# Expert feed-forward stage: software pipeline carried across token groups, deeper SBUF ring, configurable PSUM banks and lag

A Trainium2 kernel in raw Bass, reviewed for correctness before it was run.

## The reference

~~~python
import numpy as np
import jax
import jax.numpy as jnp
def _softmax(x, axis=-1):
    return jax.nn.softmax(x, axis=axis)
def _gelu(x):
    return jax.nn.gelu(x, approximate=True)
def _silu(x):
    return jax.nn.silu(x)
def _sigmoid(x):
    return jax.nn.sigmoid(x)
def _layernorm(x, axis=-1, eps=1e-05):
    m = jnp.mean(x, axis=axis, keepdims=True)
    v = jnp.var(x, axis=axis, keepdims=True)
    return (x - m) / jnp.sqrt(v + eps)
def _scatter_add(tgt, idx, src, axis=0):
    return tgt.at[idx].add(src)
def _segment_sum(src, seg, n):
    return jax.ops.segment_sum(src, seg, n)
kernel_name = 'mk_flamingo_gated_d2_seqx_r8_f2ac7b'
def setup_inputs(seed: int=0):
    np.random.seed(seed)
    _w = jnp.asarray
    def _rec_inputs():
        import jax
        import jax.numpy as jnp
        _rk = jax.random.key(seed)
        x = 0.0002417 + 0.9998 * jax.random.normal(jax.random.fold_in(_rk, 1), (64, 128, 128), jnp.float32)
        _lenS = 128 - jax.random.randint(jax.random.fold_in(_rk, 7), (64,), 0, max(1, 128 // 4) + 1, jnp.int32)
        _lenS2 = 77 - jax.random.randint(jax.random.fold_in(_rk, 8), (64,), 0, max(1, 77 // 4) + 1, jnp.int32)
        _ctx_1024P = jax.random.normal(jax.random.fold_in(_rk, 11), (64, 16, 128), jnp.float32)
        _ctx_1024c = jax.random.dirichlet(jax.random.fold_in(_rk, 511), 0.3 * jnp.ones((16,), jnp.float32), (64, 77))
        _ctx_1024t = jnp.einsum('bsk,bkd->bsd', _ctx_1024c, _ctx_1024P)
        _ctx_1024t = _ctx_1024t * jax.lax.rsqrt(jnp.mean(jnp.square(_ctx_1024t)) + 1e-12) * 0.953939
        ctx_1024 = 7.22013e-05 + 1.00017 * (_ctx_1024t + 0.3 * jax.random.normal(jax.random.fold_in(_rk, 611), (64, 77, 128), jnp.float32))
        _g = jax.random.normal(jax.random.fold_in(_rk, 9001), (2, 2), jnp.float32)
        _g = jnp.sign(_g) * jnp.maximum(jnp.abs(_g), 1.0) + (_g == 0) * 1.0
        g_xattn = _g[0]
        g_ffn = _g[1]
        return (x, ctx_1024, g_xattn, g_ffn)
    x, ctx_1024, g_xattn, g_ffn = _rec_inputs()
    def _L0_xattn_setup():
        import jax, jax.numpy as jnp
        import numpy as np
        EMBED = 128
        HEADS = 16
        HEAD_DIM = EMBED // HEADS
        EXP_DIM = 2 * HEAD_DIM
        def _feature_map(x, fm_w, fm_b):
            z = jnp.einsum('nshd,ed->nshe', x, fm_w) + fm_b
            return jnp.concatenate([jnp.exp(z), jnp.exp(-z)], axis=-1)
        key = jax.random.key(seed)
        ks = jax.random.split(key, 7)
        N, S = (4, 256)
        values = jax.random.normal(ks[0], (N, S, EMBED), dtype=jnp.float32)
        keys_ = jax.random.normal(ks[1], (N, S, EMBED), dtype=jnp.float32)
        query = jax.random.normal(ks[2], (N, S, EMBED), dtype=jnp.float32)
        fm_w = jnp.eye(HEAD_DIM, dtype=jnp.float32) + 0.02 * jax.random.normal(ks[3], (HEAD_DIM, HEAD_DIM), dtype=jnp.float32)
        fm_b = 0.02 * jax.random.normal(ks[4], (HEAD_DIM,), dtype=jnp.float32)
        fc_w = jax.random.normal(ks[5], (EMBED, HEADS * EXP_DIM), dtype=jnp.float32) * (1.0 / np.sqrt(HEADS * EXP_DIM))
        fc_b = jnp.zeros((EMBED,), dtype=jnp.float32)
        return {'values': values, 'keys': keys_, 'query': query, 'fm_w': fm_w, 'fm_b': fm_b, 'fc_w': fc_w, 'fc_b': fc_b}
    _L0_xattn_all = _L0_xattn_setup()
    _L0_xattn_in = {k: v for k, v in _L0_xattn_all.items() if k in ('fm_w', 'fm_b', 'fc_w', 'fc_b')}
    del _L0_xattn_all
    def _L0_ffn_setup():
        import jax, jax.numpy as jnp
        import numpy as np
        B, S, H, E, I, MAX_K, A_HID = (2, 256, 128, 8, 336, 6, 50)
        key = jax.random.key(seed)
        ks = jax.random.split(key, 10)
        sc = 0.02
        return {'hidden_states': jax.random.normal(ks[0], (B, S, H), dtype=jnp.float32), 'router_w': jax.random.normal(ks[1], (E, H), dtype=jnp.float32) * sc, 'actor_w1': jax.random.normal(ks[2], (A_HID, H), dtype=jnp.float32) * sc, 'actor_b1': jnp.zeros((A_HID,), dtype=jnp.float32), 'actor_w2': jax.random.normal(ks[3], (MAX_K, A_HID), dtype=jnp.float32) * sc, 'actor_b2': jnp.zeros((MAX_K,), dtype=jnp.float32), 'gate_w': jax.random.normal(ks[4], (E, I, H), dtype=jnp.float32) * sc, 'up_w': jax.random.normal(ks[5], (E, I, H), dtype=jnp.float32) * sc, 'down_w': jax.random.normal(ks[6], (E, H, I), dtype=jnp.float32) * sc}
    _L0_ffn_all = _L0_ffn_setup()
    _L0_ffn_in = {k: v for k, v in _L0_ffn_all.items() if k in ('router_w', 'actor_w1', 'actor_b1', 'actor_w2', 'actor_b2', 'gate_w', 'up_w', 'down_w')}
    del _L0_ffn_all
    def _L1_xattn_setup():
        import jax, jax.numpy as jnp
        import numpy as np
        NUM_HEADS = 16
        MAX_REL = 128
        def _relative_ids(q_len, k_len, max_rel):
            rel = jnp.arange(q_len)[:, None] - jnp.arange(k_len)[None, :]
            return jnp.clip(rel, -max_rel, max_rel) + max_rel
        key = jax.random.key(seed)
        ks = jax.random.split(key, 13)
        B, S, H = (2, 256, 128)
        hd = H // NUM_HEADS
        s = 1.0 / np.sqrt(H)
        inp = {'query': jax.random.normal(ks[0], (B, S, H), jnp.float32), 'key': jax.random.normal(ks[1], (B, S, H), jnp.float32), 'value': jax.random.normal(ks[2], (B, S, H), jnp.float32), 'Wq': jax.random.normal(ks[3], (H, H), jnp.float32) * s, 'bq': jnp.zeros((H,), jnp.float32), 'Wk': jax.random.normal(ks[4], (H, H), jnp.float32) * s, 'bk': jnp.zeros((H,), jnp.float32), 'Wv': jax.random.normal(ks[5], (H, H), jnp.float32) * s, 'bv': jnp.zeros((H,), jnp.float32), 'Wo': jax.random.normal(ks[6], (H, H), jnp.float32) * s, 'bo': jnp.zeros((H,), jnp.float32), 'rel_key_table': jax.random.normal(ks[7], (2 * MAX_REL + 1, hd), jnp.float32), 'rel_value_table': jax.random.normal(ks[8], (2 * MAX_REL + 1, hd), jnp.float32)}
        return inp
    _L1_xattn_all = _L1_xattn_setup()
    _L1_xattn_in = {k: v for k, v in _L1_xattn_all.items() if k in ('Wq', 'bq', 'Wk', 'bk', 'Wv', 'bv', 'Wo', 'bo', 'rel_key_table', 'rel_value_table')}
    del _L1_xattn_all
    def _L1_ffn_setup():
        import jax, jax.numpy as jnp
        import numpy as np
        TOP_K = 2
        key = jax.random.key(seed)
        kx, kg, k1, k2 = jax.random.split(key, 4)
        B, T, D, E, H = (4, 128, 128, 8, 256)
        x = jax.random.normal(kx, (B, T, D), dtype=jnp.float32)
        Wg = jax.random.normal(kg, (D, E), dtype=jnp.float32) * 0.02
        W1 = jax.random.normal(k1, (E, D, H), dtype=jnp.float32) * 0.02
        W2 = jax.random.normal(k2, (E, H, D), dtype=jnp.float32) * 0.02
        return {'x': x, 'Wg': Wg, 'W1': W1, 'W2': W2}
    _L1_ffn_all = _L1_ffn_setup()
    _L1_ffn_in = {k: v for k, v in _L1_ffn_all.items() if k in ('Wg', 'W1', 'W2')}
    del _L1_ffn_all
    return {'x': x, 'ctx_1024': ctx_1024, 'g_xattn': g_xattn, 'g_ffn': g_ffn, 'L0_xattn_fm_w': _L0_xattn_in['fm_w'], 'L0_xattn_fm_b': _L0_xattn_in['fm_b'], 'L0_xattn_fc_w': _L0_xattn_in['fc_w'], 'L0_xattn_fc_b': _L0_xattn_in['fc_b'], 'L0_ffn_router_w': _L0_ffn_in['router_w'], 'L0_ffn_actor_w1': _L0_ffn_in['actor_w1'], 'L0_ffn_actor_b1': _L0_ffn_in['actor_b1'], 'L0_ffn_actor_w2': _L0_ffn_in['actor_w2'], 'L0_ffn_actor_b2': _L0_ffn_in['actor_b2'], 'L0_ffn_gate_w': _L0_ffn_in['gate_w'], 'L0_ffn_up_w': _L0_ffn_in['up_w'], 'L0_ffn_down_w': _L0_ffn_in['down_w'], 'L1_xattn_Wq': _L1_xattn_in['Wq'], 'L1_xattn_bq': _L1_xattn_in['bq'], 'L1_xattn_Wk': _L1_xattn_in['Wk'], 'L1_xattn_bk': _L1_xattn_in['bk'], 'L1_xattn_Wv': _L1_xattn_in['Wv'], 'L1_xattn_bv': _L1_xattn_in['bv'], 'L1_xattn_Wo': _L1_xattn_in['Wo'], 'L1_xattn_bo': _L1_xattn_in['bo'], 'L1_xattn_rel_key_table': _L1_xattn_in['rel_key_table'], 'L1_xattn_rel_value_table': _L1_xattn_in['rel_value_table'], 'L1_ffn_Wg': _L1_ffn_in['Wg'], 'L1_ffn_W1': _L1_ffn_in['W1'], 'L1_ffn_W2': _L1_ffn_in['W2']}
def reference(x, ctx_1024, g_xattn, g_ffn, L0_xattn_fm_w, L0_xattn_fm_b, L0_xattn_fc_w, L0_xattn_fc_b, L0_ffn_router_w, L0_ffn_actor_w1, L0_ffn_actor_b1, L0_ffn_actor_w2, L0_ffn_actor_b2, L0_ffn_gate_w, L0_ffn_up_w, L0_ffn_down_w, L1_xattn_Wq, L1_xattn_bq, L1_xattn_Wk, L1_xattn_bk, L1_xattn_Wv, L1_xattn_bv, L1_xattn_Wo, L1_xattn_bo, L1_xattn_rel_key_table, L1_xattn_rel_value_table, L1_ffn_Wg, L1_ffn_W1, L1_ffn_W2):
    import jax
    import jax.numpy as jnp
    def _L0_xattn_ref(values, keys, query, fm_w, fm_b, fc_w, fc_b):
        import jax, jax.numpy as jnp
        import numpy as np
        EMBED = 128
        HEADS = 16
        HEAD_DIM = EMBED // HEADS
        EXP_DIM = 2 * HEAD_DIM
        def _feature_map(x, fm_w, fm_b):
            z = jnp.einsum('nshd,ed->nshe', x, fm_w) + fm_b
            return jnp.concatenate([jnp.exp(z), jnp.exp(-z)], axis=-1)
        N, S, _ = query.shape
        v = values.reshape(N, -1, HEADS, HEAD_DIM)
        k = keys.reshape(N, -1, HEADS, HEAD_DIM)
        q = query.reshape(N, -1, HEADS, HEAD_DIM)
        v, k, q = (_feature_map(x, fm_w, fm_b) for x in (v, k, q))
        scores = jnp.einsum('nqhd,nkhd->nhqk', q, k) / jnp.sqrt(jnp.float32(EMBED))
        attn = jax.nn.softmax(scores, axis=-1)
        out = jnp.einsum('nhql,nlhd->nqhd', attn, v)
        out = out.reshape(N, S, HEADS * EXP_DIM)
        return out @ fc_w.T + fc_b
    def _L0_ffn_ref(hidden_states, router_w, actor_w1, actor_b1, actor_w2, actor_b2, gate_w, up_w, down_w):
        import jax, jax.numpy as jnp
        import numpy as np
        B, S, H, E, I, MAX_K, A_HID = (2, 256, 128, 8, 336, 6, 50)
        probs = jax.nn.softmax(jnp.einsum('bsh,eh->bse', hidden_states, router_w).astype(jnp.float32), axis=-1)
        a_h = jax.nn.gelu(jnp.einsum('bsh,ah->bsa', hidden_states, actor_w1) + actor_b1)
        actor_logits = jnp.clip(jnp.einsum('bsa,ka->bsk', a_h, actor_w2) + actor_b2, -30.0, 30.0)
        sampled_k = jnp.argmax(actor_logits, axis=-1) + 1
        order = jnp.argsort(-probs, axis=-1)
        rank = jnp.argsort(order, axis=-1)
        mask = rank < sampled_k[..., None]
        scores = jnp.where(mask, probs, 0.0).astype(hidden_states.dtype)
        out = jnp.zeros_like(hidden_states)
        for e in range(E):
            g = jnp.einsum('bsh,ih->bsi', hidden_states, gate_w[e])
            u = jnp.einsum('bsh,ih->bsi', hidden_states, up_w[e])
            y = jnp.einsum('bsi,hi->bsh', jax.nn.silu(g) * u, down_w[e])
            out = out + scores[..., e:e + 1] * y
        return out
    def _L1_xattn_ref(query, key, value, Wq, bq, Wk, bk, Wv, bv, Wo, bo, rel_key_table, rel_value_table):
        import jax, jax.numpy as jnp
        import numpy as np
        NUM_HEADS = 16
        MAX_REL = 128
        def _relative_ids(q_len, k_len, max_rel):
            rel = jnp.arange(q_len)[:, None] - jnp.arange(k_len)[None, :]
            return jnp.clip(rel, -max_rel, max_rel) + max_rel
        B, Sq, H = query.shape
        Sk = key.shape[1]
        nh = NUM_HEADS
        hd = H // nh
        q = (query @ Wq + bq).reshape(B, Sq, nh, hd).transpose(0, 2, 1, 3)
        k = (key @ Wk + bk).reshape(B, Sk, nh, hd).transpose(0, 2, 1, 3)
        v = (value @ Wv + bv).reshape(B, Sk, nh, hd).transpose(0, 2, 1, 3)
        scores = jnp.einsum('bhqd,bhkd->bhqk', q, k)
        ids = _relative_ids(Sq, Sk, MAX_REL)
        rel_k = rel_key_table[ids]
        scores = scores + jnp.einsum('bhqd,qkd->bhqk', q, rel_k)
        scores = scores / jnp.sqrt(jnp.asarray(hd, scores.dtype))
        attn = jax.nn.softmax(scores, axis=-1)
        out = jnp.einsum('bhqk,bhkd->bhqd', attn, v)
        rel_v = rel_value_table[ids]
        out = out + jnp.einsum('bhqk,qkd->bhqd', attn, rel_v)
        out = out.transpose(0, 2, 1, 3).reshape(B, Sq, H)
        return out @ Wo + bo
    def _L1_ffn_ref(x, Wg, W1, W2):
        import jax, jax.numpy as jnp
        import numpy as np
        TOP_K = 2
        B, T, D = x.shape
        E = W1.shape[0]
        logits = jnp.einsum('btd,de->bte', x, Wg)
        probs = jax.nn.softmax(logits, axis=-1)
        top_w, top_i = jax.lax.top_k(probs, TOP_K)
        top_w = top_w / (jnp.sum(top_w, axis=-1, keepdims=True) + 1e-08)
        N = B * T
        oh = jax.nn.one_hot(top_i.reshape(N, TOP_K), E, dtype=x.dtype)
        combine = jnp.sum(oh * top_w.reshape(N, TOP_K)[..., None], axis=1)
        xt = x.reshape(N, D)
        h = jnp.einsum('td,edh->teh', xt, W1)
        h = jnp.square(jax.nn.relu(h))
        y = jnp.einsum('teh,ehd->ted', h, W2)
        out = jnp.einsum('te,ted->td', combine, y)
        return out.reshape(B, T, D)
    x = x + jnp.tanh(g_xattn[0]) * _L0_xattn_ref(ctx_1024, ctx_1024, _layernorm(x, axis=-1), L0_xattn_fm_w, L0_xattn_fm_b, L0_xattn_fc_w, L0_xattn_fc_b)
    x = x + jnp.tanh(g_ffn[0]) * _L0_ffn_ref(_layernorm(x, axis=-1), L0_ffn_router_w, L0_ffn_actor_w1, L0_ffn_actor_b1, L0_ffn_actor_w2, L0_ffn_actor_b2, L0_ffn_gate_w, L0_ffn_up_w, L0_ffn_down_w)
    x = x + jnp.tanh(g_xattn[1]) * _L1_xattn_ref(_layernorm(x, axis=-1), ctx_1024, ctx_1024, L1_xattn_Wq, L1_xattn_bq, L1_xattn_Wk, L1_xattn_bk, L1_xattn_Wv, L1_xattn_bv, L1_xattn_Wo, L1_xattn_bo, L1_xattn_rel_key_table, L1_xattn_rel_value_table)
    x = x + jnp.tanh(g_ffn[1]) * _L1_ffn_ref(_layernorm(x, axis=-1), L1_ffn_Wg, L1_ffn_W1, L1_ffn_W2)
    return x
_drawn_inputs = setup_inputs
def setup_inputs(seed=0):
    import zlib
    import numpy as np
    out = dict(_drawn_inputs(seed))
    spreads = {'g_ffn': (-1.0, 0.6),
     'L0_xattn_fc_b': (0.0, 0.8),
     'L0_ffn_actor_b1': (0.0, 0.8),
     'L0_ffn_actor_b2': (0.0, 0.8),
     'L1_xattn_bq': (0.0, 0.8),
     'L1_xattn_bk': (0.0, 0.8),
     'L1_xattn_bv': (0.0, 0.714),
     'L1_xattn_bo': (0.0, 0.691)}
    factors = {'L0_ffn_router_w': 8.0,
     'L0_ffn_actor_w1': 8.0,
     'L0_ffn_actor_w2': 8.0,
     'L0_ffn_gate_w': 8.0,
     'L0_ffn_up_w': 8.0,
     'L0_ffn_down_w': 8.0,
     'L1_ffn_Wg': 8.0,
     'L1_ffn_W1': 8.0,
     'L1_ffn_W2': 8.0}
    for name, (base, spread) in spreads.items():
        noise = np.random.default_rng([zlib.crc32(name.encode()), seed]).standard_normal(out[name].shape)
        drawn = base * np.exp(spread * noise) if base else spread * noise
        out[name] = jnp.asarray(drawn.astype(out[name].dtype))
    for name, factor in factors.items():
        out[name] = (out[name] * factor).astype(out[name].dtype)
    return out
~~~

## The kernel before

This version passed the check below.

Parts that the change does not touch are left out, as marked.

~~~python
from contextlib import ExitStack
import concourse.bass as bass
from concourse import mybir
F32 = mybir.dt.float32
F16 = mybir.dt.float16
ALU = mybir.AluOpType
ACT = mybir.ActivationFunctionType
AX_X = mybir.AxisListType.X
P = 128
D = 128
KC = 77
NH = 16
HD = D // NH
FD = 2 * HD
HQ = 4
QW = HQ * KC
EPS = 1e-5
QC = 8
QG = P // QC
KT = KC + P - QC
NE = 8
GB = 4
GT = GB * P
AH = 50
MAX_K = 6
TOP_K = 2
I0, R0, C0 = 336, 112, 3
I1, R1, C1 = 256, 128, 2
WSCALE = 256.0
RING = 4
LAG = 2
def wait(eng, sem, value):
    if isinstance(value, int) and value <= 0:
        return
    eng.wait_ge(sem, value)
def inside(n, lo, hi):
    return lo <= n < hi if isinstance(n, int) else True
def slots(eng, first, lo, hi, last, body):
    for n in range(first, lo):
        body(n, n % 2)
    with eng.Fori(0, (hi - lo) // 2) as i:
        for r in range(2):
            body(2 * i + (lo + r), (lo + r) % 2)
    for n in range(hi, last):
        body(n, n % 2)
class Program:
    pass
def layernorm_constants(nc, name, stats, mean, rstd, B):
    with ExitStack() as ctx:
        def sb(n, w):
            return ctx.enter_context(nc.sbuf_tensor(f"{name}_{n}", [P, w], F32))
        diff, var, sd, newton = sb("diff", B), sb("var", B), sb("sd", B), sb("newton", B)
        step = ctx.enter_context(nc.semaphore(f"{name}_step"))
        root = ctx.enter_context(nc.semaphore(f"{name}_root"))
        with nc.Block(name=name) as block:
# ... lines 56 to 60 left out
            def _(dve):
                done = 0
                def link(ins):
# ... lines 64 to 66 left out
                    dve.wait_ge(step, done)
                half = [stats[:, :, k] for k in range(6)]
                link(nc.vector.tensor_tensor(mean[:, :], half[1], half[4], ALU.add))
                link(nc.vector.tensor_tensor(diff[:, :], half[1], half[4], ALU.subtract))
# ... lines 71 to 83 left out
def load_x(nc, B, x, x_all, stats):
    G = 4
    with ExitStack() as ctx:
        loaded = [ctx.enter_context(nc.semaphore(f"x_loaded{g}")) for g in range(G)]
        with nc.Block(name="load") as block:
            @block.sync
            def _(sp):
                for g in range(G):
                    own = slice(g * B // G, (g + 1) * B // G)
                    sp.dma_start(x_all[:, own, :], x[own].rearrange("b q d -> q b d")).then_inc(loaded[g], 16)
            @block.vector
            def _(dve):
                for g in range(G):
                    dve.wait_ge(loaded[g], 16)
                    with dve.Fori(g * B // G, (g + 1) * B // G) as n:
                        nc.vector.bn_stats(stats[:, n, :], x_all[:, n, :])
def feature_attention(nc, B, io, x_all, stats, mean, rstd, ident, gates):
    with ExitStack() as ctx:
        def sb(n, s):
            return ctx.enter_context(nc.sbuf_tensor("a0_" + n, s, F32))
        def ps(n):
            return ctx.enter_context(nc.psum_tensor("a0_" + n, [P, 512], F32))
        def sem(n):
            return ctx.enter_context(nc.semaphore("a0_" + n))
# ... lines 108 to 138 left out
        LO, HI, LAST = 4, B - 2, B + 2
        WEIGHTS = [(w_rep, io["fm_w"]), (w_sign, io["fm_sign"]), (b_rep, io["fm_b"]), (b_sign, io["row_sign"]),
                   (head_mask, io["head_mask"]), (fc_b, io["fc_b"])]
        with nc.Block(name="a0") as block:
            @block.sync
            def _(sp):
                for t, src in WEIGHTS:
                    sp.dma_start(t[:, :], src).then_inc(weights_in, 16)
                sp.dma_start(fc_w[:, :, :], io["fc_w"]).then_inc(weights_in, 16)
                def slot(n, p):
# ... lines 149 to 153 left out
            def _(pe):
# ... lines 155 to 169 left out
                def prep_value(n, p):
                    if inside(n, 0, B):
# ... lines 172 to 175 left out
                        mm.then_inc(value_t, 1)
                def scores(n, p, u):
                    if inside(n, 0, B):
                        if u % 2 == 0:
# ... lines 180 to 242 left out
            def _(act):
# ... lines 244 to 258 left out
                def exp(n, u):
                    if inside(n, 0, B):
                        wait(act, shifted, 4 * n + u + 1)
                        nc.scalar.activation(prob[u][:, :, :], prob[u][:, :, :], ACT.Exp,
                                             scale=float(D) ** -0.5).then_inc(exped, 1)
                def copy_prob(n, u):
                    if inside(n, 0, B):
# ... lines 266 to 308 left out
            def _(dve):
                dve.wait_ge(weights_in, 16 * (len(WEIGHTS) + 1))
                nc.vector.tensor_tensor(
                    fm_w[:, :, :].rearrange("r c (g e) -> r (c g) e", e=HD),
# ... lines 313 to 324 left out
                def softmax_shift(n, u):
                    if inside(n, 0, B):
                        s = score_ps[u % 2][:, 0:QW].rearrange("q (h k) -> q h k", h=HQ)
                        wait(dve, score_ready, 4 * n + u + 1)
                        nc.vector.tensor_reduce(top[u][:, :], s, AX_X, ALU.max).then_inc(top_ready, 1)
                        wait(dve, top_ready, 4 * n + u + 1)
                        wait(dve, prob_ready, 4 * n + u - 3)
# ... lines 332 to 349 left out
                def statistics(n):
                    if inside(n, 0, B):
                        wait(dve, x_ready, n + 1)
                        nc.vector.bn_stats(stats[:, n, :], x_all[:, n, :]).then_inc(stats_ready, 1)
                def slot(n, p):
                    o = 1 - p
# ... lines 356 to 366 left out
def split_weights(nc, name, weights):
    with ExitStack() as ctx:
        loaded = ctx.enter_context(nc.semaphore(f"{name}_loaded"))
        high_ready = ctx.enter_context(nc.semaphore(f"{name}_high_ready"))
        stage = [ctx.enter_context(nc.sbuf_tensor(f"{name}_stage{k}", list(high.shape), F32))
                 for k, (_, high, _) in enumerate(weights)]
        with nc.Block(name=name) as block:
            @block.sync
            def _(sp):
                for t, (src, _, _) in zip(stage, weights):
                    sp.dma_start(t[:, :, :], src).then_inc(loaded, 16)
                    sp.wait_ge(loaded, 16 * (stage.index(t) + 1))
            @block.scalar
            def _(act):
                for k, (t, (_, high, _)) in enumerate(zip(stage, weights)):
                    act.wait_ge(loaded, 16 * (k + 1))
                    nc.scalar.activation(high[:, :, :], t[:, :, :], ACT.Copy, scale=WSCALE).then_inc(high_ready, 1)
            @block.vector
            def _(dve):
# ... lines 386 to 390 left out
def router(nc, name, B, io, x_all, mean, rstd, ident, x_high, x_low, logits, actor=None):
    G = B // GB
    with ExitStack() as ctx:
        def sb(n, s):
            return ctx.enter_context(nc.sbuf_tensor(f"{name}_{n}", s, F32))
        def ps(n):
            return [ctx.enter_context(nc.psum_tensor(f"{name}_{n}{p}", [P, GT], F32)) for p in range(2)]
        def sem(n):
            return ctx.enter_context(nc.semaphore(f"{name}_{n}"))
# ... lines 400 to 420 left out
        with nc.Block(name=name) as block:
            @block.sync
            def _(sp):
                for t, src in loads:
                    sp.dma_start(t[:, :], src).then_inc(weights_in, 16)
                sp.wait_ge(weights_in, 16 * len(loads))
            def groups(eng, body, shift=0):
                slots(eng, 0, 2, G + shift - (G + shift) % 2, G + shift, body)
            @block.vector
            def _(dve):
                dve.wait_ge(weights_in, 16 * len(loads))
                if actor:
                    nc.vector.tensor_scalar(w2[:, :], w2[:, :], 0.5, None, ALU.mult).then_inc(w2_halved, 1)
                def normalize(g, p):
                    wait(dve, turned, g - 1)
# ... lines 436 to 440 left out
                def gelu(g, p):
# ... lines 442 to 451 left out
                    nc.vector.scalar_tensor_tensor(out=hidden[p][:, :], in0=cube[p][:, :], scalar=1.0, in1=pre[p][:, :],
                                                   op0=ALU.add, op1=ALU.mult).then_inc(hidden_ready, 1)
                def group(g, p):
                    normalize(g, p)
                    wait(dve, xt_ready, g + 1)
                    wait(dve, low_ready, g - 1)
                    nc.vector.tensor_copy(x_high[:, g, :], xt[p][:, :]).then_inc(high_ready, 1)
                    if actor:
                        gelu(g, p)
# ... lines 461 to 470 left out
            def _(pe):
                pe.wait_ge(weights_in, 16 * len(loads))
                if actor:
                    pe.wait_ge(w2_halved, 1)
                def group(g, p):
# ... lines 476 to 490 left out
                    if actor:
                        wait(pe, hidden_ready, g + 1)
                        wait(pe, actor_copied, g - 1)
                        for t in range(GB):
                            mm = nc.tensor.matmul(actor_ps[p][:, MAX_K * t:MAX_K * (t + 1)],
                                                  hidden[p][:, P * t:P * (t + 1)], w2[:, :], start=True, stop=True)
                        mm.then_inc(actor_ready, 1)
                groups(pe, group)
            @block.scalar
            def _(act):
                act.wait_ge(weights_in, 16 * len(loads))
                def group(g, p):
                    wait(act, turned, g + 1)
                    wait(act, low_ready, g - 1)
                    wait(act, logits_ready, g - 1)
                    nc.scalar.activation(xt[p][:, :], turn_ps[p][:, :], ACT.Copy).then_inc(xt_ready, 1)
                    if actor:
                        wait(act, pre_ps_ready, g + 1)
                        wait(act, hidden_ready, g - 1)
                        nc.scalar.activation(pre[p][:, :], hidden_ps[p][0:AH, :], ACT.Identity,
                                             bias=b1[:, 0:1]).then_inc(pre_ready, 1)
                        wait(act, cube_ready, g + 1)
                        nc.scalar.activation(cube[p][:, :], cube[p][:, :], ACT.Tanh,
                                             scale=(2.0 / 3.141592653589793) ** 0.5).then_inc(tanh_ready, 1)
                groups(act, group)
            @block.gpsimd
            def _(pool):
                def group(g, p):
                    wait(pool, high_ready, g + 1)
                    nc.gpsimd.tensor_tensor(x_low[:, g, :], xt[p][:, :], x_high[:, g, :],
                                            ALU.subtract).then_inc(low_ready, 1)
                groups(pool, group)
def expert_scores(nc, name, B, io, logits, actor, scores, gate):
    with ExitStack() as ctx:
        def sb(n, s):
            return ctx.enter_context(nc.sbuf_tensor(f"{name}_{n}", s, F32))
# ... lines 527 to 530 left out
        consts_in = ctx.enter_context(nc.semaphore(f"{name}_consts_in"))
        step = ctx.enter_context(nc.semaphore(f"{name}_step"))
        exped = ctx.enter_context(nc.semaphore(f"{name}_exped"))
        def wide(t, n=NE):
            return t[:, :].unsqueeze(2).broadcast_to([P, B, n])
        with nc.Block(name=name) as block:
# ... lines 537 to 546 left out
            def _(dve):
# ... lines 548 to 553 left out
                l3 = logits[:, :, :].rearrange("q g (t e) -> q (g t) e", e=NE)
                link(nc.vector.tensor_reduce(one[:, :], l3, AX_X, ALU.max))
                link(nc.vector.tensor_tensor(probs[:, :, :], l3, wide(one), ALU.subtract))
                dve.wait_ge(consts_in, 32)
                if actor is not None:
                    a3 = actor[:, :, :].rearrange("q g (t k) -> q (g t) k", k=MAX_K)
                    link(nc.vector.tensor_scalar(a3, a3, 30.0, -30.0, ALU.min, ALU.max))
                    link(nc.vector.tensor_reduce(best[:, :], a3, AX_X, ALU.max))
                    link(nc.vector.tensor_tensor(a3, a3, wide(best, MAX_K), ALU.is_equal))
                    link(nc.vector.tensor_tensor(a3, a3, first[:, :].unsqueeze(1).broadcast_to([P, B, MAX_K]), ALU.mult))
                    link(nc.vector.tensor_reduce(allowed[:, :], a3, AX_X, ALU.min))
                    link(nc.vector.tensor_scalar(allowed[:, :], allowed[:, :], MAX_K + 1.0, None, ALU.add))
                else:
                    link(nc.vector.memset(allowed[:, :], float(TOP_K)))
                dve.wait_ge(exped, 1)
                link(nc.vector.tensor_reduce(total[:, :], probs[:, :, :], AX_X, ALU.add))
                link(nc.vector.reciprocal(one[:, :], total[:, :]))
                link(nc.vector.tensor_tensor(probs[:, :, :], probs[:, :, :], wide(one), ALU.mult))
                link(nc.vector.tensor_copy(rank[:, :, :], after[:, :].unsqueeze(1).broadcast_to([P, B, NE])))
                for d in range(1, NE):
                    ge, front, back = cmp_[:, :, 0:NE - d], slice(0, NE - d), slice(d, NE)
                    link(nc.vector.tensor_tensor(ge, probs[:, :, front], probs[:, :, back], ALU.is_ge))
                    link(nc.vector.tensor_tensor(rank[:, :, front], rank[:, :, front], ge, ALU.subtract))
                    link(nc.vector.tensor_tensor(rank[:, :, back], rank[:, :, back], ge, ALU.add))
                link(nc.vector.tensor_tensor(rank[:, :, :], rank[:, :, :], wide(allowed), ALU.is_lt))
                link(nc.vector.tensor_tensor(probs[:, :, :], probs[:, :, :], rank[:, :, :], ALU.mult))
                if actor is None:
                    link(nc.vector.tensor_reduce(total[:, :], probs[:, :, :], AX_X, ALU.add))
                    link(nc.vector.tensor_scalar(total[:, :], total[:, :], 1e-8, None, ALU.add))
                    link(nc.vector.reciprocal(one[:, :], total[:, :]))
                    link(nc.vector.tensor_tensor(probs[:, :, :], probs[:, :, :], wide(one), ALU.mult))
                flat = [t[:, :, :].rearrange("q n e -> q (n e)") for t in (scores[:, :, :, 0], probs)]
                link(nc.vector.tensor_scalar(flat[0], flat[1], gate, 1.0 / WSCALE, ALU.mult, ALU.mult))
def experts(nc, name, B, x_high, x_low, x_all, scores, w_in, w_down, rows, per, out=None, stats=None):
    G, M = B // GB, NE * per
    with ExitStack() as ctx:
        def sb(n, s, d=F32):
            return [ctx.enter_context(nc.sbuf_tensor(f"{name}_{n}{k}", s, d)) for k in range(RING)]
        def ps(n, k):
            return [ctx.enter_context(nc.psum_tensor(f"{name}_{n}{p}", [P, GT], F32)) for p in range(k)]
        def sem(n):
            return ctx.enter_context(nc.semaphore(f"{name}_{n}"))
        act_out, hidden = sb("act_out", [rows, GT]), sb("hidden", [rows, GT])
        high, low = sb("high", [rows, GT], F16), sb("low", [rows, GT], F16)
        in_ps = [ps(f"in{k}_", 2) for k in range(len(w_in))]
        y_ps = ps("y", 2)
        in_ready, act_ready, hidden_ready = sem("in_ready"), sem("act_ready"), sem("hidden_ready")
        high_ready, low_ready, down_done = sem("high_ready"), sem("low_ready"), sem("down_done")
        x_ready, x_stored, stats_ready = sem("x_ready"), sem("x_stored"), sem("stats_ready")
        gated = len(w_in) == 2
        def groups(eng, body):
            body(0)
            with eng.Fori(1, G) as g:
                body(g)
        with nc.Block(name=name) as block:
            @block.tensor
            def _(pe):
                def project(g, m):
                    for k, (wh, wl) in enumerate(w_in):
                        if k == 0:
                            wait(pe, hidden_ready, M * g + m - 1)
                        dst, own = in_ps[k][m % 2][0:rows, :], slice(rows * m, rows * (m + 1))
                        nc.tensor.matmul(dst, wh[:, 0, own], x_high[:, g, :], start=True, stop=False)
                        nc.tensor.matmul(dst, wl[:, 0, own], x_high[:, g, :], start=False, stop=False)
                        mm = nc.tensor.matmul(dst, wh[:, 0, own], x_low[:, g, :], start=False, stop=True)
                    mm.then_inc(in_ready, 1)
                def down(g, m):
                    e, c = m // per, m % per
                    wait(pe, low_ready, M * g + m + 1)
                    if c == 0:
                        wait(pe, x_ready, NE * g + e - 1)
                    for t in range(GB):
                        own, dst = slice(P * t, P * (t + 1)), y_ps[e % 2][:, D * t:D * (t + 1)]
                        parts = [(high, 0), (high, 1), (low, 0)]
                        for k, (h, part) in enumerate(parts):
                            mm = nc.tensor.matmul(dst, h[m % RING][:, own], w_down[part][:, m, :],
                                                  start=(c == 0 and t == 0 and k == 0), stop=(c == per - 1 and k == 2),
                                                  skip_group_check=True)
                    mm.then_inc(down_done, 1)
                def group(g):
                    for m in range(M + LAG):
                        if m < M:
                            project(g, m)
                        if m >= LAG:
                            down(g, m - LAG)
                groups(pe, group)
            @block.scalar
            def _(act):
                def split(g, m):
                    wait(act, hidden_ready, M * g + m + 1)
                    wait(act, down_done, M * g + m + 1 - RING)
                    nc.scalar.activation(high[m % RING][:, :], hidden[m % RING][:, :], ACT.Copy).then_inc(high_ready, 1)
                def group(g):
                    for m in range(M + 1):
                        if m < M:
                            wait(act, in_ready, M * g + m + 1)
                            wait(act, hidden_ready, M * g + m + 1 - RING)
                            func, scale = (ACT.Silu, 1.0 / WSCALE) if gated else (ACT.Relu, 1.0 / WSCALE ** 2)
                            nc.scalar.activation(act_out[m % RING][:, :], in_ps[0][m % 2][0:rows, :], func,
                                                 scale=scale).then_inc(act_ready, 1)
                        if m >= 1:
                            split(g, m - 1)
                groups(act, group)
            @block.vector
            def _(dve):
                def accumulate(g, e):
                    wait(dve, down_done, M * g + per * (e + 1))
                    for t in range(GB):
                        n = GB * g + t
                        wait(dve, x_ready, NE * g + e)
                        last = nc.vector.scalar_tensor_tensor(
                            out=x_all[:, n, :], in0=y_ps[e % 2][:, D * t:D * (t + 1)], scalar=scores[:, n, e, :],
                            in1=x_all[:, n, :], op0=ALU.mult, op1=ALU.add)
                    last.then_inc(x_ready, 1)
                    if e == NE - 1 and stats is not None:
                        wait(dve, x_ready, NE * (g + 1))
                        for t in range(GB):
                            n = GB * g + t
                            last = nc.vector.bn_stats(stats[:, n, :], x_all[:, n, :])
                        last.then_inc(stats_ready, 1)
                def group(g):
                    for m in range(M + LAG + 1):
                        if m < M:
                            k = m % RING
                            wait(dve, act_ready, M * g + m + 1)
                            wait(dve, low_ready, M * g + m + 1 - RING)
                            dst, a = hidden[k][:, :], act_out[k][:, :]
                            src = in_ps[-1][m % 2][0:rows, :]
                            scalar, op = (1.0 / WSCALE, ALU.mult) if gated else (0.0, ALU.max)
                            nc.vector.scalar_tensor_tensor(out=dst, in0=src, scalar=scalar, in1=a, op0=op,
                                                           op1=ALU.mult).then_inc(hidden_ready, 1)
                        e = m - LAG - 1
                        if e >= 0 and e % per == per - 1:
                            accumulate(g, e // per)
                groups(dve, group)
            @block.gpsimd
            def _(pool):
                def group(g):
                    for m in range(M):
                        k = m % RING
                        wait(pool, high_ready, M * g + m + 1)
                        nc.gpsimd.tensor_tensor(low[k][:, :], hidden[k][:, :], high[k][:, :],
                                                ALU.subtract).then_inc(low_ready, 1)
                groups(pool, group)
            if out is not None:
                @block.sync
                def _(sp):
                    def group(g):
                        wait(sp, x_ready, NE * (g + 1))
                        for t in range(GB):
                            sp.dma_start(out[GB * g + t], x_all[:, GB * g + t, :]).then_inc(x_stored, 16)
                    groups(sp, group)
                    sp.wait_ge(x_stored, 16 * B)
def relative_attention(nc, B, io, x_all, stats, mean, rstd, ident, gates, q_dram, r_dram):
    with ExitStack() as ctx:
        def sb(n, s):
            return ctx.enter_context(nc.sbuf_tensor("a1_" + n, s, F32))
        def ps(n):
            return ctx.enter_context(nc.psum_tensor("a1_" + n, [P, 512], F32))
        def sem(n):
            return ctx.enter_context(nc.semaphore("a1_" + n))
# ... lines 715 to 734 left out
        prob = [sb(f"prob{k}", [P, 4, KC]) for k in range(4)]
        score_ps = [ps(f"score{k}") for k in range(2)]
        trans_ps = [ps(f"trans{k}") for k in range(2)]
        prep_ps, rel_ps, mix_ps, fin_ps = ps("prep"), ps("rel"), ps("mix"), ps("fin")
        weights_in, weights_ready, bias_ready = sem("weights_in"), sem("weights_ready"), sem("bias_ready")
        cleared = sem("cleared")
# ... lines 741 to 753 left out
        LO, HI, LAST = 4, B - 2, B + 3
        WEIGHTS = [(w_q, "w_q"), (w_k, "w_k"), (w_v, "w_v"), (w_o, "w_o"), (b_q, "b_q"), (b_k, "b_k"), (b_v, "b_v"),
                   (b_o, "b_o"), (head_mask, "head_mask16"), (key_table, "key_table")]
        with nc.Block(name="a1") as block:
            @block.sync
            def _(sp):
                for t, src in WEIGHTS:
                    sp.dma_start(t[:, :], io[src]).then_inc(weights_in, 16)
                sp.dma_start(value_table[:, :, :], io["value_table"]).then_inc(weights_in, 16)
                def context(n, p):
# ... lines 764 to 766 left out
                def queries(n, p):
                    if inside(n, 0, B):
                        wait(sp, q_rows_ready, n + 1)
                        sp.dma_start(q_dram[p], q_rows[p][:, :, :].rearrange("q d h -> q (d h)")).then_inc(q_out, 16)
                        wait(sp, q_out, 16 * n + 16)
                        src = q_dram[p].rearrange("(g c) (d h) -> c d g h", c=QC, d=HD)
                        for c in range(QC):
                            sp.dma_start(q_pos[p][HD * c:HD * (c + 1), :, c, :], src[c]).then_inc(q_in[p], 16)
                def relative(n, p):
                    if inside(n, 0, B):
                        wait(sp, rel_copied, 4 * n + 4)
                        dst = r_dram[p].rearrange("(g c) (h d) -> c h g d", c=QC, d=HD)
                        for c in range(QC):
                            sp.dma_start(dst[c], rel_all[p][NH * c:NH * (c + 1), :, c, :]).then_inc(rel_out, 16)
                        wait(sp, rel_out, 128 * n + 128)
                        sp.dma_start(rel[p][:, :, :].rearrange("q h d -> q (h d)"), r_dram[p]).then_inc(rel_in, 16)
# ... lines 783 to 791 left out
            def _(pe):
                def prep_turn(n, p):
                    if inside(n, 0, B):
                        wait(pe, xn_ready, n + 1)
                        wait(pe, q_rows_ready, n)
                        nc.tensor.transpose(prep_ps[:, 0:P], xn[p][:, :], ident[:, :]).then_inc(xn_t, 1)
                def project(n, p):
                    if inside(n, 0, B):
                        wait(pe, xt_ready, n + 1)
# ... lines 801 to 804 left out
                def project_value(n, p):
                    if inside(n, 0, B):
                        wait(pe, xt_ready, min(n + 2, B) if isinstance(n, int) else n + 2)
                        nc.tensor.matmul(prep_ps[0:KC, 256:256 + D], ctx_t[p][:, :], w_v[:, :],
                                         start=True, stop=True).then_inc(value_ps_ready, 1)
                def query_turn(n, p):
                    if inside(n, 0, B):
# ... lines 812 to 814 left out
                        nc.tensor.transpose(prep_ps[:, 384:384 + P], q_t[p][:, :], ident[:, :]).then_inc(q_turned, 1)
                def scores(n, p, u):
                    if inside(n, 0, B):
                        if u == 0:
# ... lines 819 to 898 left out
            def _(act):
                act.wait_ge(weights_in, 16 * (len(WEIGHTS) + 1))
                def copy_xn(n, p):
                    if inside(n, 0, B):
# ... lines 903 to 932 left out
                def exp(n, u):
                    if inside(n, 0, B):
                        wait(act, shifted, 4 * n + u + 1)
                        nc.scalar.activation(prob[u][:, :, :], prob[u][:, :, :], ACT.Exp,
                                             scale=float(HD) ** -0.5).then_inc(exped, 1)
                def copy_prob(n, p, u):
                    if inside(n, 0, B):
# ... lines 940 to 968 left out
            def _(pool):
# ... lines 970 to 974 left out
                def slot(n, p):
                    if inside(n, 0, B):
# ... lines 977 to 981 left out
                        wait(pool, xn_ready, n + 1)
                        nc.gpsimd.tensor_tensor(x_all[:, n, :], x_all[:, n, :], b_o[:, :], ALU.add).then_inc(x_biased, 1)
                slots(pool, 0, LO, HI, B, slot)
            @block.vector
            def _(dve):
                dve.wait_ge(weights_in, 16 * (len(WEIGHTS) + 1))
                nc.vector.tensor_scalar(w_o[:, :], w_o[:, :], gates[:, 2:3], None, ALU.mult).then_inc(weights_ready, 1)
                nc.vector.tensor_scalar(b_o[:, :], b_o[:, :], gates[:, 2:3], None, ALU.mult).then_inc(weights_ready, 1)
# ... lines 990 to 997 left out
                def softmax_shift(n, u):
                    if inside(n, 0, B):
                        s = score_ps[u % 2][:, 0:4 * KC].rearrange("r (g k) -> r g k", g=4)
                        wait(dve, score_ready, 4 * n + u + 1)
                        nc.vector.tensor_reduce(top[u][:, :], s, AX_X, ALU.max).then_inc(top_ready, 1)
                        wait(dve, top_ready, 4 * n + u + 1)
                        wait(dve, prob_ready, 4 * n + u - 3)
# ... lines 1005 to 1034 left out
                def residual(n):
                    if inside(n, 0, B):
                        wait(dve, y_ready, n + 1)
                        wait(dve, x_biased, n + 1)
                        nc.vector.tensor_tensor(x_all[:, n, :], x_all[:, n, :], fin_ps[:, 0:D],
                                                ALU.add).then_inc(x_ready, 1)
                def statistics(n):
                    if inside(n, 0, B):
                        wait(dve, x_ready, n + 1)
                        nc.vector.bn_stats(stats[:, n, :], x_all[:, n, :]).then_inc(stats_ready, 1)
                def slot(n, p):
                    o = 1 - p
# ... lines 1047 to 1062 left out
def flamingo_kernel(nc, io, out):
    B = io["x"].shape[0]
    with ExitStack() as ctx:
        def sb(n, s):
            return ctx.enter_context(nc.sbuf_tensor(n, s, F32))
        x_all = sb("x_all", [P, B, D])
        stats, mean, rstd = sb("stats", [P, B, 6]), sb("mean", [P, B, 1]), sb("rstd", [P, B, 1])
        ident, gates = sb("ident", [P, P]), sb("gates", [P, 4])
        consts_in = ctx.enter_context(nc.semaphore("consts_in"))
        gates_ready = ctx.enter_context(nc.semaphore("gates_ready"))
        with nc.Block(name="consts") as block:
            @block.scalar
            def _(act):
                act.dma_start(ident[:, :], io["ident"]).then_inc(consts_in, 16)
                act.dma_start(gates[:, :], io["gates"]).then_inc(consts_in, 16)
                act.wait_ge(consts_in, 32)
                nc.scalar.activation(gates[:, :], gates[:, :], ACT.Tanh).then_inc(gates_ready, 1)
        load_x(nc, B, io["x"], x_all, stats)
        layernorm_constants(nc, "ln0", stats, mean[:, :, 0], rstd[:, :, 0], B)
        feature_attention(nc, B, io, x_all, stats, mean, rstd, ident, gates)
        layernorm_constants(nc, "ln1", stats, mean[:, :, 0], rstd[:, :, 0], B)
        x_high = ctx.enter_context(nc.sbuf_tensor("x_high", [P, B // GB, GT], F16))
        x_low = ctx.enter_context(nc.sbuf_tensor("x_low", [P, B // GB, GT], F16))
        logits, scores = sb("logits", [P, B // GB, GB * NE]), sb("scores", [P, B, NE, 1])
        with ExitStack() as layer:
            def parts(n, s):
                return [layer.enter_context(nc.sbuf_tensor(f"{n}_{k}", s, F16)) for k in ("high", "low")]
            actor = layer.enter_context(nc.sbuf_tensor("actor", [P, B // GB, GB * MAX_K], F32))
            w_gate, w_up = parts("w_gate", [P, 1, NE * I0]), parts("w_up", [P, 1, NE * I0])
            w_down = parts("w_down", [R0, NE * C0, D])
            split_weights(nc, "split0", [(io["gate_w"], *w_gate), (io["up_w"], *w_up), (io["down_w"], *w_down)])
            router(nc, "r0", B, io, x_all, mean, rstd, ident, x_high, x_low, logits, actor)
            expert_scores(nc, "e0", B, io, logits, actor, scores, gates[:, 1:2])
            experts(nc, "f0", B, x_high, x_low, x_all, scores, [w_gate, w_up], w_down, R0, C0, stats=stats)
        layernorm_constants(nc, "ln2", stats, mean[:, :, 0], rstd[:, :, 0], B)
        q_dram = nc.dram_tensor("queries", [2, P, D], F32).ap()
        r_dram = nc.dram_tensor("relative_values", [2, P, D], F32).ap()
        relative_attention(nc, B, io, x_all, stats, mean, rstd, ident, gates, q_dram, r_dram)
        layernorm_constants(nc, "ln3", stats, mean[:, :, 0], rstd[:, :, 0], B)
        with ExitStack() as layer:
            def parts(n, s):
                return [layer.enter_context(nc.sbuf_tensor(f"{n}_{k}", s, F16)) for k in ("high", "low")]
            w1, w2 = parts("w1", [P, 1, NE * I1]), parts("w2", [R1, NE * C1, D])
            split_weights(nc, "split1", [(io["w1"], *w1), (io["w2"], *w2)])
            router(nc, "r1", B, io, x_all, mean, rstd, ident, x_high, x_low, logits)
            expert_scores(nc, "e1", B, io, logits, None, scores, gates[:, 3:4])
            experts(nc, "f1", B, x_high, x_low, x_all, scores, [w1], w2, R1, C1, out=out)
def _layout(np, a):
    B = a["x"].shape[0]
    row = np.arange(P)
    tile = np.tile
    d = {}
    d["x"] = a["x"]
    d["ident"] = np.eye(P, dtype=np.float32)
    d["gates"] = tile(np.stack([a["g_xattn"][0], a["g_ffn"][0], a["g_xattn"][1], a["g_ffn"][1]])[None, :], (P, 1))
    d["ctx"] = a["ctx_1024"].transpose(0, 2, 1)
    d["fm_w"] = tile(a["L0_xattn_fm_w"].T, (NH, 1))
    head = row[:, None] // HD == np.arange(NH)[None, :]
    d["fm_sign"] = np.stack([head, -1.0 * head], axis=2).reshape(P, 2 * NH).astype(np.float32)
    d["fm_b"] = tile(a["L0_xattn_fm_b"], NH)[:, None]
    d["row_sign"] = np.where(row % FD < HD, 1.0, -1.0).astype(np.float32)[:, None]
    d["head_mask"] = (row[:, None] // FD == np.arange(8)[None, :]).astype(np.float32)
    d["fc_w"] = a["L0_xattn_fc_w"].T.reshape(2, P, D).transpose(1, 0, 2)
    d["fc_b"] = tile(a["L0_xattn_fc_b"][None, :], (P, 1))
    d["r0_router"] = a["L0_ffn_router_w"].T
    d["actor_w1"] = a["L0_ffn_actor_w1"].T
    d["actor_b1"] = a["L0_ffn_actor_b1"][:, None]
    d["actor_w2"] = a["L0_ffn_actor_w2"].T
# ... lines 1131 to 1134 left out
    d["up_w"] = a["L0_ffn_up_w"].reshape(NE * I0, 1, D).transpose(2, 1, 0)
    d["down_w"] = a["L0_ffn_down_w"].transpose(0, 2, 1).reshape(NE * C0, R0, D).transpose(1, 0, 2)
    d["r1_router"] = a["L1_ffn_Wg"]
    d["w1"] = a["L1_ffn_W1"].transpose(1, 0, 2).reshape(D, 1, NE * I1)
    d["w2"] = a["L1_ffn_W2"].reshape(NE * C1, R1, D).transpose(1, 0, 2)
    for n in "qkvo":
        d[f"w_{n}"] = a[f"L1_xattn_W{n}"]
# ... lines 1142 to 1151 left out
def kernel(**inputs):
# ... lines 1153 to 1157 left out
    io = {k: nc.dram_tensor(f"in_{k}", v.shape, mybir.dt.from_np(v.dtype), kind="ExternalInput").ap()
          for k, v in arrays.items()}
    out = nc.dram_tensor("out_x", arrays["x"].shape, F32, kind="ExternalOutput").ap()
# ... lines 1161 to 1164 left out
~~~

## The change

The change keeps the expert pipeline full across token groups instead of draining it at the end of each one. A helper `late` issues the trailing stage of an earlier unit, reaching back into group `g - 1` when the lag crosses the boundary, and the last units are finished after the loop. The SBUF ring grows to 8. Each layer picks its own down-projection lag and number of input PSUM banks: 3 and 3 for the gated layer, 4 and 4 for the second.

~~~diff
--- before.py
+++ after.py
@@ -26,10 +26,9 @@
 TOP_K = 2
 I0, R0, C0 = 336, 112, 3
 I1, R1, C1 = 256, 128, 2
 WSCALE = 256.0
-RING = 4
-LAG = 2
+RING = 8
 def wait(eng, sem, value):
     if isinstance(value, int) and value <= 0:
         return
     eng.wait_ge(sem, value)
@@ -583,9 +582,9 @@
                     link(nc.vector.reciprocal(one[:, :], total[:, :]))
                     link(nc.vector.tensor_tensor(probs[:, :, :], probs[:, :, :], wide(one), ALU.mult))
                 flat = [t[:, :, :].rearrange("q n e -> q (n e)") for t in (scores[:, :, :, 0], probs)]
                 link(nc.vector.tensor_scalar(flat[0], flat[1], gate, 1.0 / WSCALE, ALU.mult, ALU.mult))
-def experts(nc, name, B, x_high, x_low, x_all, scores, w_in, w_down, rows, per, out=None, stats=None):
+def experts(nc, name, B, x_high, x_low, x_all, scores, w_in, w_down, rows, per, lag, banks, out=None, stats=None):
     G, M = B // GB, NE * per
     with ExitStack() as ctx:
         def sb(n, s, d=F32):
             return [ctx.enter_context(nc.sbuf_tensor(f"{name}_{n}{k}", s, d)) for k in range(RING)]
@@ -594,9 +593,9 @@
         def sem(n):
             return ctx.enter_context(nc.semaphore(f"{name}_{n}"))
         act_out, hidden = sb("act_out", [rows, GT]), sb("hidden", [rows, GT])
         high, low = sb("high", [rows, GT], F16), sb("low", [rows, GT], F16)
-        in_ps = [ps(f"in{k}_", 2) for k in range(len(w_in))]
+        in_ps = [ps(f"in{k}_", banks) for k in range(len(w_in))]
         y_ps = ps("y", 2)
         in_ready, act_ready, hidden_ready = sem("in_ready"), sem("act_ready"), sem("hidden_ready")
         high_ready, low_ready, down_done = sem("high_ready"), sem("low_ready"), sem("down_done")
         x_ready, x_stored, stats_ready = sem("x_ready"), sem("x_stored"), sem("stats_ready")
@@ -604,16 +603,21 @@
         def groups(eng, body):
             body(0)
             with eng.Fori(1, G) as g:
                 body(g)
+        def late(g, m, by, body):
+            if m >= by:
+                body(g, m - by)
+            elif not isinstance(g, int) or g > 0:
+                body(g - 1, m - by + M)
         with nc.Block(name=name) as block:
             @block.tensor
             def _(pe):
                 def project(g, m):
                     for k, (wh, wl) in enumerate(w_in):
                         if k == 0:
-                            wait(pe, hidden_ready, M * g + m - 1)
-                        dst, own = in_ps[k][m % 2][0:rows, :], slice(rows * m, rows * (m + 1))
+                            wait(pe, hidden_ready, M * g + m + 1 - banks)
+                        dst, own = in_ps[k][m % banks][0:rows, :], slice(rows * m, rows * (m + 1))
                         nc.tensor.matmul(dst, wh[:, 0, own], x_high[:, g, :], start=True, stop=False)
                         nc.tensor.matmul(dst, wl[:, 0, own], x_high[:, g, :], start=False, stop=False)
                         mm = nc.tensor.matmul(dst, wh[:, 0, own], x_low[:, g, :], start=False, stop=True)
                     mm.then_inc(in_ready, 1)
@@ -630,31 +634,30 @@
                                                   start=(c == 0 and t == 0 and k == 0), stop=(c == per - 1 and k == 2),
                                                   skip_group_check=True)
                     mm.then_inc(down_done, 1)
                 def group(g):
-                    for m in range(M + LAG):
-                        if m < M:
-                            project(g, m)
-                        if m >= LAG:
-                            down(g, m - LAG)
+                    for m in range(M):
+                        project(g, m)
+                        late(g, m, lag, down)
                 groups(pe, group)
+                for m in range(M - lag, M):
+                    down(G - 1, m)
             @block.scalar
             def _(act):
                 def split(g, m):
                     wait(act, hidden_ready, M * g + m + 1)
                     wait(act, down_done, M * g + m + 1 - RING)
                     nc.scalar.activation(high[m % RING][:, :], hidden[m % RING][:, :], ACT.Copy).then_inc(high_ready, 1)
                 def group(g):
-                    for m in range(M + 1):
-                        if m < M:
-                            wait(act, in_ready, M * g + m + 1)
-                            wait(act, hidden_ready, M * g + m + 1 - RING)
-                            func, scale = (ACT.Silu, 1.0 / WSCALE) if gated else (ACT.Relu, 1.0 / WSCALE ** 2)
-                            nc.scalar.activation(act_out[m % RING][:, :], in_ps[0][m % 2][0:rows, :], func,
-                                                 scale=scale).then_inc(act_ready, 1)
-                        if m >= 1:
-                            split(g, m - 1)
+                    for m in range(M):
+                        wait(act, in_ready, M * g + m + 1)
+                        wait(act, hidden_ready, M * g + m + 1 - RING)
+                        func, scale = (ACT.Silu, 1.0 / WSCALE) if gated else (ACT.Relu, 1.0 / WSCALE ** 2)
+                        nc.scalar.activation(act_out[m % RING][:, :], in_ps[0][m % banks][0:rows, :], func,
+                                             scale=scale).then_inc(act_ready, 1)
+                        late(g, m, 1, split)
                 groups(act, group)
+                split(G - 1, M - 1)
             @block.vector
             def _(dve):
                 def accumulate(g, e):
                     wait(dve, down_done, M * g + per * (e + 1))
@@ -670,23 +673,25 @@
                         for t in range(GB):
                             n = GB * g + t
                             last = nc.vector.bn_stats(stats[:, n, :], x_all[:, n, :])
                         last.then_inc(stats_ready, 1)
+                def finish(g, m):
+                    if m % per == per - 1:
+                        accumulate(g, m // per)
                 def group(g):
-                    for m in range(M + LAG + 1):
-                        if m < M:
-                            k = m % RING
-                            wait(dve, act_ready, M * g + m + 1)
-                            wait(dve, low_ready, M * g + m + 1 - RING)
-                            dst, a = hidden[k][:, :], act_out[k][:, :]
-                            src = in_ps[-1][m % 2][0:rows, :]
-                            scalar, op = (1.0 / WSCALE, ALU.mult) if gated else (0.0, ALU.max)
-                            nc.vector.scalar_tensor_tensor(out=dst, in0=src, scalar=scalar, in1=a, op0=op,
-                                                           op1=ALU.mult).then_inc(hidden_ready, 1)
-                        e = m - LAG - 1
-                        if e >= 0 and e % per == per - 1:
-                            accumulate(g, e // per)
+                    for m in range(M):
+                        k = m % RING
+                        wait(dve, act_ready, M * g + m + 1)
+                        wait(dve, low_ready, M * g + m + 1 - RING)
+                        dst, a = hidden[k][:, :], act_out[k][:, :]
+                        src = in_ps[-1][m % banks][0:rows, :]
+                        scalar, op = (1.0 / WSCALE, ALU.mult) if gated else (0.0, ALU.max)
+                        nc.vector.scalar_tensor_tensor(out=dst, in0=src, scalar=scalar, in1=a, op0=op,
+                                                       op1=ALU.mult).then_inc(hidden_ready, 1)
+                        late(g, m, lag + 1, finish)
                 groups(dve, group)
+                for m in range(M - lag - 1, M):
+                    finish(G - 1, m)
             @block.gpsimd
             def _(pool):
                 def group(g):
                     for m in range(M):
@@ -1092,9 +1097,9 @@
             w_down = parts("w_down", [R0, NE * C0, D])
             split_weights(nc, "split0", [(io["gate_w"], *w_gate), (io["up_w"], *w_up), (io["down_w"], *w_down)])
             router(nc, "r0", B, io, x_all, mean, rstd, ident, x_high, x_low, logits, actor)
             expert_scores(nc, "e0", B, io, logits, actor, scores, gates[:, 1:2])
-            experts(nc, "f0", B, x_high, x_low, x_all, scores, [w_gate, w_up], w_down, R0, C0, stats=stats)
+            experts(nc, "f0", B, x_high, x_low, x_all, scores, [w_gate, w_up], w_down, R0, C0, 3, 3, stats=stats)
         layernorm_constants(nc, "ln2", stats, mean[:, :, 0], rstd[:, :, 0], B)
         q_dram = nc.dram_tensor("queries", [2, P, D], F32).ap()
         r_dram = nc.dram_tensor("relative_values", [2, P, D], F32).ap()
         relative_attention(nc, B, io, x_all, stats, mean, rstd, ident, gates, q_dram, r_dram)
@@ -1105,9 +1110,9 @@
             w1, w2 = parts("w1", [P, 1, NE * I1]), parts("w2", [R1, NE * C1, D])
             split_weights(nc, "split1", [(io["w1"], *w1), (io["w2"], *w2)])
             router(nc, "r1", B, io, x_all, mean, rstd, ident, x_high, x_low, logits)
             expert_scores(nc, "e1", B, io, logits, None, scores, gates[:, 3:4])
-            experts(nc, "f1", B, x_high, x_low, x_all, scores, [w1], w2, R1, C1, out=out)
+            experts(nc, "f1", B, x_high, x_low, x_all, scores, [w1], w2, R1, C1, 4, 4, out=out)
 def _layout(np, a):
     B = a["x"].shape[0]
     row = np.arange(P)
     tile = np.tile
~~~

## The check

The check is the build for the chip, then a run in the instruction-level simulator with its race detector on. The run must end, and the outputs must be finite and agree with the reference within bounds. The ways it can end:

A. it passes
B. a data race: two accesses to the same memory (SBUF, PSUM or DRAM) that nothing orders, a PSUM bank conflict among them
C. a semaphore race: a wait that different increments can meet, or an increment or clear that is not ordered with a wait and can change what the wait sees
D. deadlock or hang: instructions wait on each other for ever, whether the build finds the cycle, the simulator stops, or the run times out
E. NaN or inf turns up in an output or on the way
F. wrong values: finite, but they differ from the reference by more than the check allows
G. a read of memory that was never written or still holds another tile's data, or an access out of bounds
H. the build refuses the kernel: no space, an operand or instruction that the hardware rules do not allow, or a check of the builder such as low-precision accumulation
I. the chip stops the program with an error

## The review, before the run

Number the units U = M·g + m. Layer f0 has M = 24, per = 3, lag = 3, banks = 3. Layer f1 has M = 16, per = 2, lag = 4, banks = 4. B = 64 gives G = 16.

**Index continuity over groups.** Buffers are picked by `m % RING`, `m % banks` and `e % 2`, not by U, so each modulus must divide its count. 24 and 16 are multiples of 8, 24 is a multiple of 3, 16 is a multiple of 4, and NE = 8 is even. No slot sequence jumps at a group boundary.

**Coverage of `late`.**
- PE: slot m issues `down(m - lag)`. For m < lag it issues `down(g - 1, m - lag + M)`, skipped only for the integer g = 0. The tail covers `range(M - lag, M)`, so each unit runs once and in order.
- ACT: `split` trails by one, and the tail issues `split(G - 1, M - 1)`.
- DVE in f0: the last loop slot finishes unit 19 and the tail 20..23. In f1 the loop ends at 10 and the tail is 11..15. Each `accumulate(g, e)` runs once.
- In the loop g is at least 1, so `g - 1` never goes below 0. Wait values built from it are positive.

**Input PSUM banks.** `project` waits for `M * g + m + 1 - banks`, which means hidden(U − banks) is finished. DVE computes that after `act_ready`, so the ACT read of `in_ps[0]` and the DVE read of `in_ps[-1]` are both over before PE rewrites the bank. `in_ready` is raised after both gated projections.

**`y_ps`.** `down` at c = 0 waits `x_ready >= NE*g + e - 1`, which is the completed accumulation of e − 2, the last user of that bank. `accumulate` waits `down_done >= M*g + per*(e+1)`, the last unit of e. The single `start` per bank is unchanged, and the interleaved projections go to other banks.

**SBUF ring.**
- `act_out`: rewritten after hidden(U − 8).
- `hidden`: rewritten after low(U − 8), which follows split(U − 8), so both readers are done.
- `high`: `split` waits for down(U − 8), which itself follows the Pool read.
- `low`: Pool waits on `high_ready`, and so inherits the same down(U − 8).

**Deadlock.** This place deserves the least trust.
- DVE at slot U computes hidden(U), then may wait for down(U − lag − 1). PE issues that at slot U − 1, before project(U).
- That down needs low(U − lag − 1), whose split ACT issues at slot U − lag, before act_out(U).
- Its `x_ready` wait concerns an accumulation that DVE has already passed.
- project(U) needs hidden(U − banks), from an earlier slot.
- split(U) needs down(U − 8), at PE slot U − 5 in f0 and U − 4 in f1, ahead of project(U + 1).
- Every dependency points backwards, and group boundaries are ordinary slots in this sequence.

**Semaphores.** Each compute semaphore has one incrementing engine. Totals are M·G on the unit semaphores and NE·G on `x_ready`. The output DMA waits `NE * (g + 1)`, and later accumulations touch only other groups' rows.

**Space.** PSUM: f0 uses 2·3 + 2 = 8 banks of 2 KiB, exactly what the Trainium skill's PSUM page gives. f1 uses 6. The router's PSUM tensors are scoped to its own closed stack. SBUF: the ring takes 8·(2 + 2 + 1 + 1) = 48 KiB per partition. About 106 KiB are live in f0, so about 154 KiB in all, under the roughly 208 KiB usable by the skill's SBUF page.

**Build details.** Every visible use of `LAG` is removed, and both calls pass `lag, banks` in signature order. Subtracting from a loop expression already occurs in `4 * n + u - 3`. Dynamic rows `GB * (g - 1) + t` stay within 0..59.

**Numerics and uninitialised reads.** The arithmetic and the accumulation order per row are unchanged. `bn_stats` still waits for `NE * (g + 1)`. Every ring slot is written before it is read.

Chances: A 91%, B 3%, C 1%, D 2%, E 0.5%, F 1%, G 0.5%, H 1%, I 0%.

Forecast: A

## The result

The version passed the check.

## Which parts matter

Each of these was run through the same check:

- the change without its part at lines 30 to 31 (from `RING = 4`) of the kernel before: passed the check

## Why

Call units U = M·g + m. Layer f0 has M = 24, lag 3 and 3 banks. Layer f1 has M = 16, lag 4 and 4 banks.

**Input banks across a group boundary.** Before the change, PE drained each group: `project` of a new group came after `down` of the last unit, which waits on `low_ready`. So every hidden activation of the old group was already finished. That drain is gone, and `wait(pe, hidden_ready, M * g + m + 1 - banks)` is the wait meant to guard a bank across the boundary.

This wait names the last user of `in_ps[k][m % banks]` in every slot, those after a boundary included, only if `banks` divides M. 24 is a multiple of 3 and 16 of 4. With 3 banks in f1, unit 16 would write bank 0 after 14 hidden activations (units 0 to 13), while unit 15 also uses bank 0 and might still be unread. That would be a race (not run).

`hidden_ready` also covers the ACT reader. DVE increments it after waiting on `act_ready`.

**Each trailing unit once.** `late` covers `down`, `split` and `finish`, and the tails complete them. DVE trails by `lag + 1`, so in f0 its last loop slot finishes unit 19 and the tail `range(M - lag - 1, M)` takes 20 to 23.

Starting that tail at `M - lag` would skip unit 20, where 20 % 3 = 2, so expert 6 of the last group would never be accumulated. `accumulate(15, 7)` would then wait for `x_ready` 127 with the count at 126, a hang (not run). The guard `not isinstance(g, int) or g > 0` keeps the first group from calling a body with g = -1.

**Output banks.** `wait(pe, x_ready, NE * g + e - 1)` makes PE wait until expert e − 2 has been added before its bank is started again. Because `late` passes `g - 1` together with the shifted m, the count stays right across the boundary. NE = 8 is even, so `e % 2` keeps alternating. The smallest value the loop passes here is 5: f1, g = 1, expert 6.

**The SBUF ring.** `act_out`, `hidden` and `high` each have a wait with `- RING`. `low` has none of its own on PE. It is safe because Pool waits on `high_ready`, and `split` waited on `down_done` for the unit one ring earlier before it raised that semaphore.

The run with lines 30 to 31 left as before kept a ring of 4 with lags of 3 and 4, and passed. So the deeper ring is not what makes the pipeline correct.

The count agrees. With ring 4 and lag 4, PE issues `down` of unit U − 4 in slot U, before `project` of U + 1. In ACT's order, for every unit but the last, `act_out` of U + 1 comes before `split` of U. ACT therefore reaches that split's wait after `project` of U + 1 has finished, and PE has by then passed that `down`. For the last unit, PE issues the `down` it waits on inside the loop. 4 and 8 both divide 24 and 16.

**Space.** f0 takes 2·3 + 2 = 8 PSUM banks, all there are. A fourth bank per input would need 10 (not run).

**Not settled.** No run removed `late`, a tail or the bank counts alone, so those rest on the counts above. No run shows that the version is faster, or that a ring of 8 gains anything over 4.

## On a chip

The pass does not show how the chip's accumulate bits behave for `y_ps`, where one `start` per expert must clear the bits for four column blocks. The Trainium skill's page on PSUM says a first matmul clears them over the whole 2 KiB bank in the quadrants written, which fits this code. Whether the longer pipeline saves time on a chip rests on nothing shown.

## The review in hindsight

The forecast was right. The step that decided it was "each modulus must divide its count", checked for ring, input banks and expert parity. It closes the group boundary, the one place where the old drain had hidden the question for the input banks.

The deadlock section then placed the waits it listed against the issue order of the engine that satisfies each; it did not list the `- RING` waits of `act_out` and `hidden`. Its conclusion, "Every dependency points backwards", holds for both sets of numbers. The coverage count of the DVE tail (20..23 and 11..15) was also exact.

The review worked only with a ring of 8. It did not ask whether a ring of 4 would do, and the extra run shows that it does. That takes nothing from the forecast. No real flaw appears in the steps themselves.

## What to carry to other kernels

When a per-group drain is removed, look for buffers that the drain was protecting without any wait of their own. Each index taken modulo a depth within the group must then have that depth divide the group's count, or the running wait names the wrong user after a boundary. Count the trailing stages to the last unit, with the tail start derived from each engine's own lag. A depth that also appears in its waits may be free to vary among divisors of that count, but check its waits against the issue order again: here a ring of 4 passed as well as 8.
